# A change to a kernel

A Trainium2 kernel in raw Bass. Each change is traced through the code before it is run; then its result is given, and at the end why.

## The inputs

From the reference program:

~~~python
kernel_name = 'mk_early_fusion_d1_tok_img768_r4_0e612b'
~~~

The reference program's inputs, by name, type and shape:

~~~text
x: float32 [32, 3, 224, 224]
txt: float32 [32, 77, 192]
L0_tok_W: float32 [192, 3, 16, 16]
L0_tok_b: float32 [192]
L0_attn_dw_w: float32 [192, 1, 9]
L0_attn_pw_w: float32 [12, 16, 16]
L0_attn_pw_b: float32 [192]
L0_attn_ak_w: float32 [12, 9, 16]
L0_attn_ak_b: float32 [108]
L0_attn_pt_w: float32 [192, 192]
L0_attn_pt_b: float32 [192]
L0_ffn_Wg: float32 [192, 8]
L0_ffn_W1: float32 [8, 192, 1024]
L0_ffn_W2: float32 [8, 512, 192]
~~~

## The kernel

This version passes the check below. Parts that the changes do not touch are left out, as marked.

~~~python
import numpy as np
import concourse.bass as bass
from concourse import mybir
from contextlib import ExitStack
B, CIN, IMG, PATCH = 32, 3, 224, 16
GRID = IMG // PATCH
CURVE = 16
TI, TT, D = CURVE * CURVE, 77, 192
L = TI + TT
KC = CIN * PATCH * PATCH // 128
H, IPG, K = 12, 16, 9
PAD = (K - 1) // 2
D2 = D - 128
HA = 128 // IPG
HB = H - HA
E, TOPK, HID = 8, 2, 512
# ... lines 17 to 25 left out
BODY, HALF = 8, 3
UNITS = max(2 * k + min((E - k) * -(-TOPK * CAP // CHUNK), (TOPK * N + (E - k) * (CHUNK - 1)) // CHUNK) for k in range(E))
NHALF = UNITS % 2 + E
# ... lines 29 to 34 left out
CT = [128, 128, TT]
ROW = 2 * D + H * K
SEG, R = 32, 11
LROWS = SEG * R + 2 * PAD
GIMG = 128 // SEG
NG = B // GIMG
FULL, RL = L // R, L % R
SLICES = [(0, 6), (6, R)]
NSL = len(SLICES)
WIDE = max(b - a for a, b in SLICES)
PAIRS = [min(2 * n, R - 2) for n in range(-(-R // 2))]
AFTER = sum(r + 2 <= SLICES[0][1] for r in PAIRS)
BIG = 1e30
# ... lines 48 to 53 stand in the diff
def build(nc, x, txt, wpatch, tokb, dw, pw, pwb, akA, akB, akb, ptA, ptB, ptb, wg, wgpair, W1, W2,
          ident, lower, revrank, valid, slotbase, tokid, tiling, out):
    fp32, fp16, i32, u16 = mybir.dt.float32, mybir.dt.float16, mybir.dt.int32, mybir.dt.uint16
    ALU, ACT, AX = mybir.AluOpType, mybir.ActivationFunctionType, mybir.AxisListType
    rows = nc.dram_tensor("token_rows", (B, LROWS, ROW), fp32, kind="Internal").ap()
    xslots = nc.dram_tensor("expert_inputs", (NS + TS, XW), u16, kind="Internal").ap()
    begun = nc.dram_tensor("adds_begun", (2, BODY), i32, kind="Internal").ap()
    def wait(eng, sem, value):
        if isinstance(value, int) and value <= 0:
            return
        eng.wait_ge(sem, value)
    def settled(eng):
        eng.sem_inc(passed, 1)
    top = ExitStack()
    with top:
# ... lines 69 to 72 left out
        sb, _, sem = allocator(top)
# ... lines 74 to 93 left out
        def split_high(act, e, raw):
            if e >= EARLY:
                act.wait_ge(w_low, e - 1)
            nc.scalar.mul(w_all[:, e, 0, :], raw, WSCALE).then_inc(w_high, 1)
        def split_low(dve, e, raw, pieces=1):
            dve.wait_ge(w_high, e + 1)
            for lo in range(0, WROW, WROW // pieces):
                part = slice(lo, lo + WROW // pieces)
                ins = nc.vector.scalar_tensor_tensor(w_all[:, e, 1, part], raw[:, part], WSCALE, w_all[:, e, 0, part],
                                                     ALU.mult, ALU.subtract)
            ins.then_inc(w_low, 1)
        slab_end = slab[0] + E * 2 * WROW * 2
        def in_slab(name, shape):
            size = 4 * int(np.prod(shape[1:]))
            at = slab[0]
            slab[0] += -(-size // 32) * 32
            assert slab[0] <= slab_end
            return nc.alloc_sbuf_tensor_at(name, shape, fp32, offset=at)
# ... lines 112 to 117 left out
        with st:
            sb, pb, sem = allocator(st)
            idn = sb("identity", [128, 128])
            xb = [in_slab(f"patches{u}", [128, 2, KC * TI]) for u in range(2)]
            wp_sb = in_slab("wp_sb", [128, KC, D])
            tokb_sb = sb("tokb_sb", [128, 2 * D])
            dw_sb = sb("dw_sb", [128, 2, K])
            pw_sb = in_slab("pw_sb", [128, 2, 128])
# ... lines 126 to 139 stand in the diff
            rs = sb("rstd", [128, 2, 6])
            tmp6 = sb("tmp6", [128, 2, 6])
            cst = sb("pool_constants", [128, 4, R])
            vx = [sb(f"window_values{b}", [128, (R + 2 * PAD) * D]) for b in range(2)]
            kb = [sb(f"kb{b}", [128, R * H, K]) for b in range(2)]
            hg = [sb(f"hidden_group{b}", [128, R, D]) for b in range(2)]
            xn = sb("group_normed", [128, R, D])
            akb_sb = sb("akb_sb", [128, H * K])
            kmax = sb("kmax", [128, R * H])
            ksum = sb("ksum", [128, R * H])
# ... lines 150 to 155 stand in the diff
            stats2 = sb("stats2", [128, R, 6])
            mv2 = sb("mean_var2", [128, R, 2])
            rs2 = sb("rstd2", [128, 2, R])
# ... lines 159 to 164 left out
            NB = NBODY * BODY
# ... lines 166 to 179 left out
            bankT = [pb(f"bankT{c}") for c in range(2)]
            bankK = [pb(f"bankK{c}") for c in range(2)]
            bankL = [bankK[0], bankK[1], bankH[0]]
            prodL = [w_all[:, 2, u, 0:2 * SLICES[0][1] * D].bitcast(fp32) for u in range(2)]
            bankV = pb("bankV")
            bankN = pb("bankN")
            LG, CN = 256, 448
# ... lines 187 to 194 left out
            row_stored = [sem(f"row_stored{u}") for u in range(2)]
            conv_w_ready = sem("conv_w_ready")
# ... lines 197 to 200 left out
            ln_step, ln2_step = sem("ln_step"), sem("ln2_step")
            cst_set = sem("cst_set")
# ... lines 203 to 208 stand in the diff
            v_evac = sem("v_evac")
            kern_ready = sem("kern_ready")
# ... lines 211 to 225 left out
            idx_ready, scattered, rows_sent = sem("idx_ready"), sem("scattered"), sem("rows_sent")
            h_stored = [sem(f"h_stored{s}") for s in range(NSL)]
# ... lines 228 to 234 stand in the diff
            NCONST = 16 * (len(CONSTS) - NFIRST)
            FILLS = 3
            NFILL = 2 * FILLS
            NQ = len(PAIRS)
            NLN = 4
            LCOLS = [min(512, SLICES[0][1] * D - b * 512) for b in range(len(bankL))]
            STORES = [GIMG + int(lo < RL) for lo, _ in SLICES]
# ... lines 242 to 245 left out
            def last(p):
                return p == NPAIR - 1
            @block.sync
            def _(sp):
# ... lines 250 to 252 left out
                def load_txt(p):
                    u = p % 2
                    wait(sp, row_stored[u], 64 * (p // 2))
                    sp.dma_start(rowb[u][0:TT, 2, :, D:2 * D], txt[2 * p:2 * p + 2, :, :].rearrange("b t d -> t b d"))\
                      .then_inc(txt_loaded[u], 16)
                def store(p):
                    u = p % 2
                    sp.wait_ge(v_evac, 3 * p + 3)
                    sp.wait_ge(kern_evac, 3 * p + 3)
                    for m in range(2):
                        img = rows[2 * p + m:2 * p + m + 1, :, :]
                        sp.dma_start(img[:, PAD:PAD + TI, :].rearrange("b (c p) f -> p (b c) f", p=128),
                                     rowb[u][:, 0:2, m, :]).then_inc(row_stored[u], 16)
                        sp.dma_start(img[:, PAD + TI:PAD + L, :].rearrange("b p f -> p (b f)"),
                                     rowb[u][0:TT, 2, m, :]).then_inc(row_stored[u], 16)
                def load_window(g, u):
                    b = g % 2
                    sp.wait_ge(row_stored[u], 64 * (g + 1))
                    wait(sp, window_done, NSL * (g - 1))
                    for m in range(2 * u, 2 * u + 2):
                        seg = rows[g * GIMG + m:g * GIMG + m + 1, :, :]
                        ps = slice(m * SEG, (m + 1) * SEG)
                        body = seg[:, PAD:PAD + SEG * R, :].rearrange("b (s r) f -> (b s) r f", r=R)
                        sp.dma_start(kb[b][ps, :, :].rearrange("p (r h) k -> p r (h k)", h=H),
                                     body[:, :, 2 * D:ROW]).then_inc(vk_loaded[b], 16)
# ... lines 278 to 293 left out
                def store_slice(g, s):
                    sp.wait_ge(window_done, NSL * g + s + 1)
                    lo, hi = SLICES[s]
# ... lines 297 to 301 left out
                    for m in range(GIMG):
                        sp.dma_start(dst[m:m + 1, 0:FULL * R, :].rearrange("m (s r) d -> (m s) r d", r=R)[:, lo:hi, :],
                                     own[m * SEG:m * SEG + FULL, lo:hi, :]).then_inc(h_stored[s], 16)
# ... lines 305 to 336 left out
                for u in range(2):
                    sp.wait_ge(row_stored[u], 64 * NPAIR // 2)
# ... lines 339 to 347 left out
            def _(pool):
# ... lines 349 to 357 left out
                def layer_norm(mean, var, tmp, res, n, done, at, back=2):
                    TTn = nc.gpsimd.tensor_tensor
                    TTn(tmp[:, 0, :], var, cst[:, 1, 0:n], ALU.add).then_inc(done, 1)
                    pool.wait_ge(done, at + 1)
                    TTn(res[:, 0, :], tmp[:, 0, :], cst[:, 0, 0:n], ALU.pow).then_inc(done, 1)
                    pool.wait_ge(done, at + 2)
                    TTn(tmp[:, 1, :], mean, res[:, 0, :], ALU.mult).then_inc(done, 1)
                    pool.wait_ge(done, at + 3)
                    TTn(res[:, 1, :], tmp[:, 1, :], cst[:, back, 0:n], ALU.mult).then_inc(done, 1)
                def pair_norm(p):
                    pool.wait_ge(var_done, p + 1)
                    wait(pool, qn_ready, p)
                    layer_norm(mean[:, :], var[:, :], tmp6, rs, 6, ln_step, NLN * p, back=3)
                def slice_norm(g, s):
                    ss, n = slice(*SLICES[s]), NSL * g + s
                    pool.wait_ge(aggr2_done, n + 1)
                    wait(pool, xn_ready, n + 1 - NSL)
# ... lines 375 to 382 left out
                def scatter(g, half):
# ... lines 384 to 391 left out
                    if half:
                        pool.wait_ge(scattered, 16 * NSC * (g + 1))
                        pool.sem_inc(rows_sent, 1)
# ... lines 395 to 427 left out
            def _(act):
# ... lines 429 to 445 left out
                def moments(p):
                    u = p % 2
                    act.wait_ge(h_in_rows, 2 * p + 2)
                    act.wait_ge(txt_loaded[u], 16 * (p // 2 + 1))
                    wait(act, ln_step, NLN * p)
                    wait(act, tq_ready, 3 * p - 3)
                    settled(act)
                    def spare(n):
                        return qn[u][:, n // 2, n % 2 * D:(n % 2 + 1) * D]
                    for n in range(6):
                        ins = nc.scalar.activation(spare(n), rowb[u][:, n // 2, n % 2, D:2 * D], ACT.Identity,
                                                   scale=-1 / (D * ROOT), accum_out=mean[:, n:n + 1])
                        if n == 5:
                            ins.then_inc(mean_done, 1)
                        yield
                    act.wait_ge(mean_done, p + 1)
                    for n in range(6):
                        ins = nc.scalar.activation(spare(n), rowb[u][:, n // 2, n % 2, D:2 * D], ACT.Square,
                                                   bias=mean[:, n:n + 1], scale=1 / ROOT, accum_out=var[:, n:n + 1])
                        if n == 5:
                            ins.then_inc(var_done, 1)
                        yield
                def all_of(steps):
                    for _ in steps:
                        pass
                def normalise(p):
                    u = p % 2
                    act.wait_ge(ln_step, NLN * (p + 1))
                    wait(act, tq_ready, 3 * p - 3)
                    for c in (0, 1, 2):
                        for m in range(2):
                            parts = [(0, 0, D)] if m == 0 else [(2 * 128, 0, 128), (D, 128, D2)]
                            for to, ch, n in parts:
                                ins = nc.scalar.activation(
                                    qn[u][:, c, to:to + n], rowb[u][:, c, m, D + ch:D + ch + n], ACT.Identity,
                                    bias=rs[:, 1, 2 * c + m:2 * c + m + 1], scale=rs[:, 0, 2 * c + m:2 * c + m + 1])
                    ins.then_inc(qn_ready, 1)
                def tiles_out(p):
                    u = p % 2
                    for t in range(3):
# ... lines 486 to 492 stand in the diff
                        act.wait_ge(kern_ready, 3 * p + c + 1)
# ... lines 494 to 503 stand in the diff
                    act.wait_ge(ln2_step, NLN * (n + 1))
                    wait(act, xl_ready, n + 1 - NSL)
                    wait(act, tr_ready, NQ * g)
                    for r in range(*SLICES[s]):
                        ins = nc.scalar.activation(xn[:, r, :], hg[g % 2][:, r, :], ACT.Identity,
                                                   bias=rs2[:, 1, r:r + 1], scale=rs2[:, 0, r:r + 1])
                    ins.then_inc(xn_ready, 1)
                def high_parts(g, s):
                    act.wait_ge(xn_ready, NSL * g + s + 1)
                    if s == 0:
                        wait(act, rows_sent, g - 1)
                    ss = slice(*SLICES[s])
                    nc.scalar.copy(xrow16[g % 2][:, ss, 0:D], xn[:, ss, :]).then_inc(xh_ready, 1)
                def routing_out(g, lo, hi, beside=()):
                    for n in range(lo, hi):
                        act.wait_ge(tr_ready, NQ * g + n + 1)
                        if n == 0:
                            wait(act, lg_ready, g)
                        if n > 1:
                            act.wait_ge(routed, (NQ - 1) * g + n - 1)
                        nc.scalar.copy(xTr[n % 2][:, :], bankT[n % 2][:, 0:384]).then_inc(tr_evac, 1)
                        for _ in range(4 if beside else 0):
                            next(beside, None)
# ... lines 527 to 531 left out
                    nc.scalar.activation(ex[:, :], gap[:, :], ACT.Exp).then_inc(ex_ready, 1)
                all_of(moments(0))
                normalise(0)
# ... lines 535 to 545 stand in the diff
                        fill(1)
                    if it:
                        exponentials(it - 1)
                    tiles_out(p + 1)
                    scores_out(p)
# ... lines 551 to 560 stand in the diff
                        fill(2)
                    if not last(p + 1):
                        tiles_out(p + 2)
# ... lines 564 to 571 left out
                routing_out(NG - 2, 0, 3)
                exponentials(NG - 1)
                routing_out(NG - 2, 3, NQ)
# ... lines 575 to 580 left out
                act.wait_ge(tap_summed, K)
                for b, n in enumerate(LCOLS):
                    ins = nc.scalar.copy(hg[(NG - 1) % 2][:, :, :].rearrange("p r d -> p (r d)")[:, b * 512:b * 512 + n],
                                         bankL[b][:, 0:n])
                ins.then_inc(sum_out, 1)
                split_high(act, 2, raw_at(4))
                normalise_slice(NG - 1, 0)
                routing_out(NG - 1, 0, 2)
                high_parts(NG - 1, 0)
                routing_out(NG - 1, 2, AFTER)
                normalise_slice(NG - 1, 1)
                routing_out(NG - 1, AFTER, NQ)
# ... lines 593 to 595 left out
                    split_high(act, e, raw_at(e + 2))
            @block.vector
            def _(dve):
# ... lines 599 to 605 stand in the diff
                V.memset(empty[0], 0)
                V.memset(empty[1], 0)
                V.memset(ones[:, :], 1.0)
                V.memset(base[:, :], 0.0)
                V.memset(zeros, 0.0).then_inc(zeroed, 1)
                def patches_out(p):
                    u = p % 2
                    wait(dve, row_stored[u], 64 * (p // 2))
                    for c in range(2):
                        dve.wait_ge(h_ready, 2 * p + c + 1)
                        V.tensor_tensor(rowb[u][:, c, :, D:2 * D],
                                        bankH[c][:, 0:2 * D].rearrange("p (m d) -> p m d", m=2),
                                        tokb_sb[:, :].rearrange("p (m d) -> p m d", m=2), ALU.add)\
                            .then_inc(h_in_rows, 1)
                def attend(p, t):
                    u = p % 2
# ... lines 622 to 635 stand in the diff
                    counted[0] += 1
                    return counted[0]
                def after(k):
                    dve.wait_ge(step, k)
                def softmax_top(g):
                    own = kb[g % 2]
                    dve.wait_ge(vk_loaded[g % 2], loads(g, 3))
                    kbf = own[:, :, :].rearrange("p (r h) k -> p r (h k)", h=H)
                    a = done(V.tensor_tensor(kbf, kbf, akb_sb[:, :].unsqueeze(1).to_broadcast([128, R, H * K]), ALU.add))
# ... lines 645 to 647 left out
                    V.tensor_tensor(own[:, :, :], own[:, :, :], kmax[:, :].unsqueeze(2).to_broadcast([128, R * H, K]),
                                    ALU.subtract).then_inc(sc_ready, 1)
                def softmax_end(g):
# ... lines 651 to 656 left out
                    V.tensor_tensor(own[:, :, :], own[:, :, :], krec[:, :].unsqueeze(2).to_broadcast([128, R * H, K]),
                                    ALU.mult).then_inc(weights_done, 1)
                    dve.wait_ge(weights_done, g + 1)
                def tap(g, s, k, to):
                    lo, hi = SLICES[s]
# ... lines 662 to 665 left out
                def window(g, s):
                    lo, hi = SLICES[s]
                    acc = hg[g % 2][:, lo:hi, :].rearrange("p a d -> p (a d)")
                    made, added = {}, {}
                    def mult(k):
# ... lines 671 to 688 left out
                def slice_stats(g, s):
                    settled(dve)
                    for r in range(*SLICES[s]):
                        ins = V.bn_stats(stats2[:, r, :], hg[g % 2][:, r, :])
                        if r == SLICES[s][0]:
                            ins.then_inc(window_done, 1)
# ... lines 695 to 697 left out
                    for r in range(*SLICES[s]):
                        ins = V.bn_aggr(mv2[:, r, :], stats2[:, r, :])
                    ins.then_inc(aggr2_done, 1)
                def top_two(g):
# ... lines 702 to 704 left out
                    dve.sem_inc(lg_read, 1)
# ... lines 706 to 725 left out
                    V.tensor_tensor(gap[:, :], m12[:, 1, :], m12[:, 0, :], ALU.subtract).then_inc(gap_ready, 1)
# ... lines 727 to 733 left out
                def offsets(g):
# ... lines 735 to 738 left out
                    dve.sem_inc(pre_read, 1)
                def places(g):
# ... lines 741 to 775 left out
                    wait(dve, rows_sent, g - 1)
# ... lines 777 to 785 left out
                def tile_list():
# ... lines 787 to 793 left out
                    expert, first, row, part_ = (prod[0][:, n * NB:(n + 1) * NB] for n in range(4))
# ... lines 795 to 846 left out
                    d = done(V.tensor_scalar(part_, expert, float(E - 1), None, ALU.min))
# ... lines 848 to 850 left out
                    grouped = part_.rearrange("p (i t) -> p i t", t=BODY)
                    d = done(V.tensor_tensor(grouped, grouped, places8.unsqueeze(1).to_broadcast([128, NBODY, BODY]), ALU.mult))
                    after(max(a, b, r))
                    a = done(V.tensor_tensor(half_row, half_row, half_numbers, ALU.add))
                    r = done(V.tensor_scalar(row, row, float(TS), float(NS), ALU.mult, ALU.min))
                    b = done(V.tensor_tensor(tile_first[:, :], first, unused, ALU.min))
                    after(max(a, d))
                    a = done(V.scalar_tensor_tensor(half_row, own[:, 0:1].to_broadcast([128, NHALF]), 2.0, half_row,
                                                    ALU.mult, ALU.add))
                    d = done(V.tensor_reduce(expert[:, 0:NBODY], grouped, AX.X, ALU.add))
                    after(max(a, r))
                    a = done(V.tensor_scalar(at_halves(row), half_row, float(CHUNK), float(NS), ALU.mult, ALU.min))
                    after(max(a, d))
                    a = done(V.tensor_copy(tile_row[:, :], row))
                    d = done(V.tensor_copy(tile_experts[:, :], expert[:, 0:NBODY]))
                    after(max(a, b, c, d))
# ... lines 867 to 876 stand in the diff
                        while weighted[0] <= g:
                            yield False
                        if g == 0:
                            dve.wait_ge(fill_done, 16 * NFILL)
                        for s in range(NSL):
                            for _ in window(g, s):
# ... lines 883 to 885 left out
                sums = windows()
                def part(n):
# ... lines 888 to 893 stand in the diff
                    if it:
                        patches_out(p + 1)
# ... lines 896 to 898 left out
                    if it > 1:
                        part(2)
                    attend(p, 1)
                    if it:
# ... lines 903 to 912 stand in the diff
                    if not last(p + 1):
                        patches_out(p + 2)
                    part(6)
                    attend(p + 1, 1)
                    part(8)
# ... lines 918 to 924 stand in the diff
                part(2 * NSL * K)
                softmax_top(g)
                softmax_end(g)
                own = window(g, 1)
                for k in range(K):
# ... lines 930 to 939 left out
                    if k >= 1:
                        next(own)
                        next(own)
# ... lines 943 to 956 left out
            def _(pe):
                T_ = nc.tensor
                def patch(p):
                    u = p % 2
                    pe.wait_ge(x_loaded[u], 16 * (p // 2 + 1))
                    for c in range(2):
                        wait(pe, h_in_rows, 2 * p + c - 1)
                        for m in range(2):
                            for kc in range(KC):
                                mm = T_.matmul(bankH[c][:, m * D:(m + 1) * D],
                                               xb[u][:, m, kc * TI + c * 128:kc * TI + c * 128 + 128],
                                               wp_sb[:, kc, :], start=(kc == 0), stop=(kc == KC - 1))
                        mm.then_inc(h_ready, 1)
                def transposes(p):
                    u = p % 2
                    pe.wait_ge(qn_ready, p + 1)
                    for t in range(3):
                        wait(pe, qT_done, 3 * p + t - 1)
                        for c in range(3):
                            T = CT[c]
                            mm = T_.transpose(bankT[(u + t) % 2][:, c * 128:c * 128 + T],
                                              qn[u][0:T, c, TILE_AT[t]:TILE_AT[t] + 128], idn[0:T, 0:T])
                        mm.then_inc(tq_ready, 1)
                def conv(p, t, beside=None, at=()):
# ... lines 981 to 1002 stand in the diff
                    wait(pe, kern_evac, 3 * p + c)
                    if c == 0 and p > 3:
                        if p % 2:
                            pe.wait_ge(lg_read, p // 2 - 1)
                        wait(pe, pre_read, p // 2 - 2)
                    T, n = CT[c], HA * K
                    for t in range(3):
                        mm = T_.matmul(bankN[0:T, t * n:(t + 1) * n], ca[u][:, t, 128 * c:128 * c + T],
                                       (akB_sb if t == 2 else akA_sb)[:, :], start=True, stop=True)
                    mm.then_inc(kern_ready, 1)
                def logits(g, p):
                    pe.wait_ge(qT_done, 3 * min(p + 1, NPAIR))
                    pe.wait_ge(kern_evac, 3 * p)
                    wait(pe, pre_read, g)
                    for n, r in enumerate(PAIRS):
                        have = sum(r + 1 >= hi for _, hi in SLICES) + 1
                        pe.wait_ge(xn_ready, NSL * g + have)
                        if n > 1:
                            pe.wait_ge(tr_evac, NQ * g + n - 1)
                        for i in range(3):
                            mm = T_.transpose(bankT[n % 2][:, i * 128:(i + 1) * 128],
                                              xn[:, r:r + 2, :].rearrange("p r d -> p (r d)")[:, i * 128:(i + 1) * 128],
                                              idn[:, :])
                        mm.then_inc(tr_ready, 1)
# ... lines 1027 to 1029 left out
                    route(g, NQ - 1).then_inc(lg_ready, 1)
                    yield
                def route(g, n):
                    r = PAIRS[n]
                    pe.wait_ge(tr_evac, NQ * g + n + 1)
# ... lines 1035 to 1037 left out
                    mm = T_.matmul(bankN[:, LG + r * E:LG + (r + 2) * E], xTr[n % 2][:, 128:256], wgP[:, :], start=False,
                                   stop=True)
                    if n < NQ - 1:
                        mm.then_inc(routed, 1)
                    return mm
                def counts_before(g):
                    pe.wait_ge(cnt_ready, g + 1)
                    pe.wait_ge(kern_evac, 3 * min(2 * g + 6, NPAIR))
                    T_.matmul(bankN[:, CN:CN + 16], low_sb[:, :], cnt[:, :], start=True, stop=True)
                    T_.matmul(bankN[:, CN + 16:CN + 32], ones[:, 0:128], cnt[:, :], start=True, stop=True)\
# ... lines 1048 to 1054 left out
                pe.wait_ge(conv_w_ready, 1)
                for it in range(NG):
                    p, h = 2 * it, it - 2
                    router = logits(h, p + 1) if it > 1 else None
                    for t in range(3):
                        conv(p, t)
# ... lines 1061 to 1063 left out
                    transposes(p + 1)
                    for c in range(3):
# ... lines 1066 to 1074 stand in the diff
                    if not last(p + 1):
                        transposes(p + 2)
                    for c in range(3):
# ... lines 1078 to 1081 left out
                for _ in logits(h, NPAIR):
# ... lines 1083 to 1087 left out
                for b, n in enumerate(LCOLS):
                    T_.matmul(bankL[b][:, 0:n], idn[:, :], hgf[:, b * 512:b * 512 + n], start=True, stop=False)
                for k in range(K):
                    pe.wait_ge(tap_made, k + 1)
                    for b, n in enumerate(LCOLS):
                        mm = T_.matmul(bankL[b][:, 0:n], idn[:, :], prodL[k % 2][:, b * 512:b * 512 + n],
                                       start=False, stop=(k == K - 1))
                    mm.then_inc(tap_summed, 1)
# ... lines 1096 to 1101 left out
        with st:
            sb, pb, sem = allocator(st)
            NX, NY, NMETA, SPARE = 4, 2, 4, 16
# ... lines 1105 to 1149 left out
            def _(sp):
                def body(i, tiles):
                    for t in range(tiles):
# ... lines 1153 to 1156 left out
                        wait(sp, up_ready, NJ * (n - NX + 1))
# ... lines 1158 to 1160 left out
                        sp.dma_start(xT[b][:, 0:3 * nch * CHUNK].rearrange("p (q s) -> p q s", q=3),
                                     tile[:, 0:META].bitcast(fp16), transpose=True).then_inc(xT_loaded[b], 16)
                        wait(sp, meta_done, n - NX + 1)
# ... lines 1164 to 1169 left out
            def _(pool):
# ... lines 1171 to 1195 left out
            def _(act):
                def body(i, tiles):
                    for t in range(tiles):
# ... lines 1199 to 1204 left out
                        def high(j):
                            act.wait_ge(prod_done, NJ * n + j + 1)
                            if j == 0:
                                wait(act, y_ready, n - 1)
                            nc.scalar.copy(hh[v][:, j, 0:s], hf[j % 2][:, 0:s]).then_inc(hi_done, 1)
                        for j in range(NJ):
                            act.wait_ge(gate_ready, NJ * n + j + 1)
                            wait(act, prod_done, NJ * n + j - 1)
# ... lines 1213 to 1219 left out
            def _(dve):
                V = nc.vector
                def evac_y(i, t):
                    n, v = BODY * i + t, t % 2
                    wait(dve, added[t % NY], adds(t % NY, i, t - NY + 1))
                    dve.wait_ge(y_ready, n + 1)
                    for c in range(chunks(i, t)):
                        last = V.tensor_scalar(yb[t % NY][:, c, :], bankY[v][:, c * D:(c + 1) * D],
                                               wsl[t % NMETA][:, c, :], None, ALU.mult)
                    last.then_inc(y_evac, 1)
                def body(i, tiles):
                    for t in range(tiles):
# ... lines 1232 to 1235 left out
                        wait(dve, added[before % NY], adds(before % NY, i, before + 1))
                        word = slot_meta[b][:, 0:nch, :].bitcast(fp32)
                        V.tensor_copy(meta[t % NMETA][:, 0:nch, :], slot_meta[b][:, 0:nch, :].bitcast(i32)[:, :, 0:1])
                        wait(dve, meta_done, n)
                        V.scalar_tensor_tensor(mine[:, 0:nch, :], word[:, :, 3:4], tile_rank[:, bass.ds(n, 1)], word[:, :, 2:3],
                                               ALU.is_equal, ALU.mult).then_inc(mine_done, 1)
# ... lines 1242 to 1245 left out
                        for j in range(NJ):
                            dve.wait_ge(silu_done, NJ * n + j + 1)
                            dve.wait_ge(up_ready, NJ * n + j + 1)
                            wait(dve, lo_done, NJ * n + j - 1)
# ... lines 1250 to 1265 left out
            def _(pe):
                T_ = nc.tensor
                def up(i, t, at):
# ... lines 1269 to 1275 left out
                    for j in range(NJ):
                        for half, o, ready in ((1, bankG[j % 2][:, 0:s], gate_ready), (0, bankU[j][:, 0:s], up_ready)):
                            if half:
                                wait(pe, silu_done, NJ * n + j - 1)
                            else:
                                wait(pe, prod_done, NJ * (n - 1) + j + 1)
                            lo = half * HID + j * 128
# ... lines 1283 to 1286 left out
                            T_.matmul(o, w(1, F1 + lo), both, start=False, stop=True).then_inc(ready, 1)
                def down(i, t, at):
# ... lines 1289 to 1292 left out
                    wait(pe, y_evac, n - 1)
                    for c in range(chunks(i, t)):
                        cs = slice(c * CHUNK, (c + 1) * CHUNK)
                        o = bankY[v][:, c * D:(c + 1) * D]
                        for j in range(NJ):
                            T_.matmul(o, hh[v][:, j, cs], w(0, j), start=(j == 0), stop=False)
                            T_.matmul(o, hh[v][:, j, cs], w(1, j), start=False, stop=False)
                            mm = T_.matmul(o, hl[v][:, j, cs], w(0, j), start=False, stop=(j == NJ - 1))
# ... lines 1301 to 1303 left out
                def body(i, tiles):
# ... lines 1305 to 1309 left out
                    for t in range(tiles):
                        at = weights_of(experts, t)
# ... lines 1312 to 1331 left out
def _layout(a):
# ... lines 1333 to 1365 left out
    half = (nth % BODY == HALF) & (nth >= BODY) & (nth < BODY * (NHALF + 1))
# ... lines 1367 to 1391 left out
~~~

## The check

Each version is built for the chip and then run in the instruction-level simulator with its race detector on. The run must end, and the outputs must be finite and agree with the reference within bounds. A version can fail by a data race, a semaphore race, a deadlock, NaN or inf, wrong values, a read of memory that it has not written, or a refusal by the build. The simulator fills memory that was never written with NaN and refuses most reads of bytes that still belong to an earlier tile. The race detector takes semaphore waits and drains, with what follows from them, as order. Queue order serves between TensorE's matmuls and transposes, except in the row-tile case below; on another engine it does not order a compute instruction's write after an earlier compute instruction's read, whatever the distance. It also counts as data races, when nothing orders them, two engines on one PSUM bank and 32-partition quadrant, reads included; two matmuls from different row tiles of one tiling mode into one bank and quadrant; and two Pool instructions in which different Q7 cores both read or both write the same 16 partitions, the cores being counted from each operand's start partition. A wait on an engine's compute instruction covers its earlier compute instructions. Most reads of SBUF or PSUM bytes last written under another tensor's name are refused, padding included.

## Change 1, to the kernel above

~~~diff
--- before.py
+++ after.py
@@ -48,6 +48,7 @@
 LOB, LOA, META = D, D + D2, 2 * D
 XW = META + 8
 WSCALE = 64.0
+CSCALE = 256.0
 F1, NJ = 2 * HID, HID // 128
 EARLY, MIDDLE = 3, 5
 WROW = 2 * F1 + NJ * D
@@ -126,14 +127,16 @@
             pwb_sb = sb("pwb_sb", [128, 2])
             akA_sb = in_slab("akA_sb", [128, HA * K])
             akB_sb = in_slab("akB_sb", [128, 2 * HB * K])
-            ptA_sb = in_slab("ptA_sb", [128, D])
-            ptB_sb = sb("ptB_sb", [128, 2 * D])
-            ptb_sb = sb("ptb_sb", [128, 2 * D])
-            conv_w = in_slab("conv_w", [128, 2, K, 128])
+            pt16 = sb("value_weights", [128, 2, 3 * D], fp16)
+            bias16 = sb("value_bias", [96, 2 * D], fp16)
+            pick = sb("bias_rows", [96, 128], fp16)
+            conv_w = in_slab("conv_w", [128, 2, K * 128])[:, :, :].rearrange("p t f -> p (t f)").bitcast(fp16)\
+                .rearrange("p (t s k c) -> p t s k c", t=2, s=2, c=128)
             rowb = [in_slab(f"rowbuf{u}", [128, 3, 2, ROW]) for u in range(2)]
             qn = [in_slab(f"normed{u}", [128, 3, 2 * D]) for u in range(2)]
             TILE_AT = [0, 2 * 128, 128]
-            qT = [in_slab(f"normedT{u}", [128, 3, L + 2 * PAD]) for u in range(2)]
+            qT = [in_slab(f"normedT{u}", [128, 3, L + 2 * PAD])[:, :, :].rearrange("p t f -> p (t f)").bitcast(fp16)
+                  .rearrange("p (s t f) -> p s t f", s=2, t=3) for u in range(2)]
             ca = [in_slab(f"conv_attn{u}", [128, 3, L]) for u in range(2)]
             mean = sb("scaled_minus_mean", [128, 6])
             var = sb("variance", [128, 6])
@@ -150,6 +153,9 @@
             krec = sb("krec", [128, R * H])
             prod = [sb(f"prod{n}", [128, WIDE * D]) for n in range(2)]
             zeros = kb[0][:, :, :].rearrange("p a k -> p (a k)")[:, 0:ROW]
+            conv32 = vx[1][:, 0:2 * K * 128].rearrange("p (t k c) -> p t k c", t=2, k=K)
+            pt32 = vx[1][:, 2 * K * 128:2 * K * 128 + 3 * D]
+            ptb32 = vx[1][:, 2 * K * 128 + 3 * D:2 * K * 128 + 5 * D]
             EMPTY = FILL_ROWS * XW // 2
             raw0 = vx[(NG - 2) % 2][:, 0:WROW]
             empty = [prod[v][:, 0:EMPTY].bitcast(u16).rearrange("p (j f) -> p j f", f=XW) for v in range(2)]
@@ -203,6 +209,7 @@
             qn_ready = sem("qn_ready")
             tq_ready = sem("tq_ready")
             qT_done = sem("qT_done")
+            low_done = sem("low_done")
             key_ready = sem("key_ready")
             ca_done = sem("ca_done")
             v_ready = sem("v_ready")
@@ -228,7 +235,7 @@
             block = st.enter_context(nc.Block())
             CONSTS = [(idn[:, :], ident), (wp_sb[:, :, :], wpatch), (tokb_sb[:, :], tokb), (dw_sb[:, :, :], dw),
                       (pw_sb[:, :, :], pw), (pwb_sb[:, :], pwb), (akA_sb[:, :], akA), (akB_sb[:, :], akB),
-                      (ptA_sb[:, :], ptA), (ptB_sb[:, :], ptB), (ptb_sb[:, :], ptb),
+                      (pt32[:, 0:D], ptA), (pt32[:, D:3 * D], ptB), (ptb32, ptb),
                       (akb_sb[:, :], akb), (wgA[:, :], wg[0:128, :]), (wgP[:, :], wgpair), (wgC[:, :], wg[D2:D, :]), (low_sb[:, :], lower),
                       (rev[:, :], revrank), (val[:, :], valid), (sbase[:, :], slotbase), (tid[:, :], tokid), (tl[:, :], tiling)]
             NFIRST = 3
@@ -486,7 +493,15 @@
                         act.wait_ge(tq_ready, 3 * p + t + 1)
                         if t == 0:
                             wait(act, ca_done, 3 * p - 3)
-                        nc.scalar.copy(qT[u][:, t, PAD:PAD + L], bankT[(u + t) % 2][:, 0:L]).then_inc(qT_done, 1)
+                        nc.scalar.copy(qT[u][:, 0, t, PAD:PAD + L], bankT[(u + t) % 2][:, 0:L])
+                        nc.scalar.copy(ca[u][:, t, :], bankT[(u + t) % 2][:, 0:L]).then_inc(qT_done, 1)
+                def values_out(p, t):
+                    u, T = p % 2, CT[t]
+                    act.wait_ge(v_ready, 3 * p + t + 1)
+                    if t == 0:
+                        wait(act, row_stored[u], 64 * (p // 2))
+                    nc.scalar.mul(rowb[u][0:T, t, :, 0:D], bankV[0:T, 0:2 * D].rearrange("p (m d) -> p m d", m=2),
+                                  1 / CSCALE).then_inc(v_evac, 1)
                 def scores_out(p):
                     u = p % 2
                     for c in range(3):
@@ -494,10 +509,10 @@
                         if c == 0:
                             wait(act, row_stored[u], 64 * (p // 2))
                         T = CT[c]
-                        nc.scalar.copy(rowb[u][0:T, c, :, 2 * D:2 * D + HA * K],
-                                       bankN[0:T, 0:2 * HA * K].rearrange("p (m k) -> p m k", m=2))
-                        nc.scalar.copy(rowb[u][0:T, c, :, 2 * D + HA * K:ROW],
-                                       bankN[0:T, 2 * HA * K:2 * H * K].rearrange("p (m k) -> p m k", m=2))\
+                        nc.scalar.mul(rowb[u][0:T, c, :, 2 * D:2 * D + HA * K],
+                                      bankN[0:T, 0:2 * HA * K].rearrange("p (m k) -> p m k", m=2), 1 / CSCALE)
+                        nc.scalar.mul(rowb[u][0:T, c, :, 2 * D + HA * K:ROW],
+                                      bankN[0:T, 2 * HA * K:2 * H * K].rearrange("p (m k) -> p m k", m=2), 1 / CSCALE)\
                           .then_inc(kern_evac, 1)
                 def normalise_slice(g, s):
                     n = NSL * g + s
@@ -535,11 +550,25 @@
                 tiles_out(0)
                 for it in range(NG):
                     p = 2 * it
-                    all_of(moments(p + 1))
+                    second = moments(p + 1)
+                    if it:
+                        values_out(p, 0)
+                    for _ in range(6):
+                        next(second)
+                    if it:
+                        values_out(p, 1)
+                    all_of(second)
                     if it > 1:
                         normalise_slice(it - 2, 0)
+                    if it == 0:
+                        normalise(1)
+                        values_out(0, 0)
+                        values_out(0, 1)
+                    values_out(p, 2)
+                    if it > 1:
                         high_parts(it - 2, 0)
-                    normalise(p + 1)
+                    if it:
+                        normalise(p + 1)
                     if it == 0:
                         act.wait_ge(empty_set, 2)
                         fill(0)
@@ -551,10 +580,15 @@
                     if it > 1:
                         normalise_slice(it - 2, 1)
                     following = () if last(p + 1) else moments(p + 2)
+                    values_out(p + 1, 0)
                     if it > 1:
-                        routing_out(it - 2, 0, NQ, following)
+                        routing_out(it - 2, 0, 3, following)
+                        values_out(p + 1, 1)
+                        routing_out(it - 2, 3, NQ, following)
                     else:
                         all_of(following)
+                        values_out(p + 1, 1)
+                    values_out(p + 1, 2)
                     if not last(p + 1):
                         normalise(p + 2)
                     if it == 0:
@@ -599,7 +633,7 @@
                 V = nc.vector
                 V.memset(fulls[:, :, :], 0.0)
                 for u in range(2):
-                    V.memset(qT[u][:, :, :], 0.0)
+                    V.memset(qT[u][:, :, :, :], 0.0)
                     V.memset(rowb[u][:, 2, :, D:2 * D], 0.0)
                 for n in range(2):
                     V.memset(xrow[n][:, :, META:XW], 0)
@@ -622,14 +656,14 @@
                     dve.wait_ge(key_ready, 3 * p + t + 1)
                     wait(dve, kern_ready, 3 * p - 3)
                     V.scalar_tensor_tensor(ca[u][:, t, :], bankK[(u + t) % 2][:, 0:L],
-                                           pwb_sb[:, t // 2:t // 2 + 1], qT[u][:, t, PAD:PAD + L],
+                                           pwb_sb[:, t // 2:t // 2 + 1], ca[u][:, t, :],
                                            ALU.add, ALU.mult).then_inc(ca_done, 1)
-                    T = CT[t]
-                    dve.wait_ge(v_ready, 3 * p + t + 1)
-                    V.tensor_tensor(rowb[u][0:T, t, :, 0:D],
-                                    bankV[0:T, 0:2 * D].rearrange("p (m d) -> p m d", m=2),
-                                    ptb_sb[0:T, :].rearrange("p (m d) -> p m d", m=2), ALU.add)\
-                        .then_inc(v_evac, 1)
+                def low_tiles(p):
+                    u = p % 2
+                    dve.wait_ge(qT_done, 3 * p + 3)
+                    wait(dve, v_ready, 3 * p - 3)
+                    V.tensor_tensor(qT[u][:, 1, :, PAD:PAD + L], ca[u][:, :, :], qT[u][:, 0, :, PAD:PAD + L],
+                                    ALU.subtract).then_inc(low_done, 1)
                 counted = [0]
                 def done(ins):
                     ins.then_inc(step, 1)
@@ -867,10 +901,36 @@
                 dve.wait_ge(first_loaded, 16 * NFIRST)
                 patches_out(0)
                 dve.wait_ge(const_loaded, NCONST)
+                b = done(V.memset(pick[:, :], 0.0))
+                a = done(V.tensor_scalar(pw_sb[:, :, :], pw_sb[:, :, :], CSCALE, None, ALU.mult))
+                after(a)
+                for n in range(3):
+                    V.memset(pick[32 * n:32 * n + 1, :], 1.0)
                 for t in range(2):
-                    for k in range(K):
-                        ins = V.tensor_scalar(conv_w[:, t, k, :], pw_sb[:, t, :], dw_sb[:, t, k:k + 1], None, ALU.mult)
-                ins.then_inc(conv_w_ready, 1)
+                    a = done(V.tensor_tensor(conv32[:, t, :, :], pw_sb[:, t, :].unsqueeze(1).to_broadcast([128, K, 128]),
+                                             dw_sb[:, t, :].unsqueeze(2).to_broadcast([128, K, 128]), ALU.mult))
+                b = done(V.tensor_scalar(pt32, pt32, CSCALE, None, ALU.mult))
+                c = done(V.tensor_scalar(ptb32, ptb32, CSCALE, None, ALU.mult))
+                done(V.tensor_scalar(pwb_sb[:, :], pwb_sb[:, :], CSCALE, None, ALU.mult))
+                after(max(a, b, c))
+                for t in range(2):
+                    a = done(V.tensor_copy(conv_w[:, t, 0, :, :], conv32[:, t, :, :]))
+                b = done(V.tensor_copy(pt16[:, 0, :], pt32))
+                c = done(V.tensor_copy(bias16[:, :], ptb32[0:96, :]))
+                after(max(a, b, c))
+                for t in range(2):
+                    V.tensor_tensor(conv_w[:, t, 1, :, :], conv32[:, t, :, :], conv_w[:, t, 0, :, :], ALU.subtract)
+                V.tensor_tensor(pt16[:, 1, :], pt32, pt16[:, 0, :], ALU.subtract)
+                for n in range(1, 3):
+                    for m in range(n, 3):
+                        ps = slice(32 * m, 32 * m + 32)
+                        c = done(V.tensor_tensor(ptb32[ps, :], ptb32[ps, :], bias16[ps, :], ALU.subtract))
+                    after(c)
+                    for m in range(n, 3):
+                        ps = slice(32 * m, 32 * m + 32)
+                        c = done(V.tensor_copy(bias16[ps, :], ptb32[ps, :]))
+                    after(c)
+                dve.sem_inc(conv_w_ready, 1)
                 weighted = [0]
                 def windows():
                     for g in range(NG - 1):
@@ -888,6 +948,7 @@
                     while n and next(sums, False):
                         n -= 1
                 patches_out(1)
+                low_tiles(0)
                 for it in range(NG):
                     p, g, h = 2 * it, it - 1, it - 2
                     attend(p, 0)
@@ -903,10 +964,14 @@
                         softmax_top(g)
                     attend(p, 2)
                     if it > 1:
-                        part(14)
+                        part(9)
+                        low_tiles(p + 1)
+                        part(5)
                     if it:
                         softmax_end(g)
                         weighted[0] = it
+                    if it < 2:
+                        low_tiles(p + 1)
                     if it == 1:
                         part(12)
                     attend(p + 1, 0)
@@ -918,7 +983,10 @@
                     attend(p + 1, 2)
                     if it > 1:
                         top_two(h)
-                    part(9 if it > 1 else 15)
+                    part(6 if it > 1 else 10)
+                    if not last(p + 1):
+                        low_tiles(p + 2)
+                    part(3 if it > 1 else 5)
                 g, h = NG - 1, NG - 2
                 offsets(h - 1)
                 places(h - 1)
@@ -981,22 +1049,31 @@
                     u = p % 2
                     pe.wait_ge(qT_done, 3 * p + t + 1)
                     wait(pe, ca_done, 3 * p + t - 1)
-                    for k in range(K):
-                        mm = T_.matmul(bankK[(u + t) % 2][:, 0:L], conv_w[:, t // 2, k, :],
-                                       qT[u][:, t, k:k + L], start=(k == 0), stop=(k == K - 1))
-                        if k == K - 1:
-                            mm.then_inc(key_ready, 1)
-                        if k in at:
-                            next(beside)
+                    n = 0
+                    for part_, half in ((0, 0), (1, 0), (0, 1)):
+                        if half:
+                            pe.wait_ge(low_done, p + 1)
+                        for k in range(K):
+                            mm = T_.matmul(bankK[(u + t) % 2][:, 0:L], conv_w[:, t // 2, part_, k, :],
+                                           qT[u][:, half, t, k:k + L], start=(n == 0), stop=(n == 3 * K - 1))
+                            if n == 3 * K - 1:
+                                mm.then_inc(key_ready, 1)
+                            if n in at:
+                                next(beside)
+                            n += 1
                 def values(p, c):
                     u = p % 2
                     pe.wait_ge(qT_done, 3 * p + 3)
                     wait(pe, v_evac, 3 * p + c)
                     T, lo = CT[c], PAD + 128 * c
-                    T_.matmul(bankV[0:T, 0:D], qT[u][:, 0, lo:lo + T], ptA_sb[:, :], start=True, stop=False)
-                    T_.matmul(bankV[0:T, D:2 * D], qT[u][:, 1, lo:lo + T], ptA_sb[:, :], start=False, stop=False)
-                    T_.matmul(bankV[0:T, 0:2 * D], qT[u][:, 2, lo:lo + T], ptB_sb[:, :], start=False, stop=True)\
-                      .then_inc(v_ready, 1)
+                    T_.matmul(bankV[0:T, 0:2 * D], pick[:, 0:T], bias16[:, :], start=True, stop=False)
+                    for half, parts in ((0, (0, 1)), (1, (0,))):
+                        for t, cols, ws in ((0, slice(0, D), slice(0, D)), (1, slice(D, 2 * D), slice(0, D)),
+                                            (2, slice(0, 2 * D), slice(D, 3 * D))):
+                            for part_ in parts:
+                                mm = T_.matmul(bankV[0:T, cols], qT[u][:, half, t, lo:lo + T], pt16[:, part_, ws],
+                                               start=False, stop=(half == 1 and t == 2))
+                    mm.then_inc(v_ready, 1)
                 def scores(p, c):
                     u = p % 2
                     pe.wait_ge(ca_done, 3 * p + 3)
@@ -1066,9 +1143,9 @@
                         scores(p, c)
                     conv(p + 1, 0)
                     values(p + 1, 0)
-                    conv(p + 1, 1, router, (1, 3, 5) if it > 1 else ())
+                    conv(p + 1, 1, router, (4, 13, 22) if it > 1 else ())
                     values(p + 1, 1)
-                    conv(p + 1, 2, router, (1, 3, 5, 7) if it > 1 else ())
+                    conv(p + 1, 2, router, (2, 10, 18, 26) if it > 1 else ())
                     values(p + 1, 2)
                     if p + 3 < NPAIR:
                         patch(p + 3)
~~~

### Trace

1. The hunks, in order.
- CSCALE = 256.
- `ptA_sb`, `ptB_sb`, `ptb_sb` give way to `pt16`, `bias16`, `pick`. `conv_w` and `qT` become fp16 views with a high/low axis.
- `conv32`, `pt32`, `ptb32` are views in `vx[1]`. Semaphore `low_done` is new. Three CONSTS targets move.
- `tiles_out` copies into `qT` high and `ca`. `values_out` puts the bankV evacuation on ScalarE. `scores_out` divides by 256.
- The ScalarE loop is reordered. The qT memset is 4-D. `attend` works in place on `ca`, and `low_tiles` is new.
- Weight preparation is rewritten, `low_tiles` calls are placed, and `part` counts are split.
- `conv` has 27 matmuls, `values` has a bias matmul plus 9, and the router slots move.

2. Shapes. `conv_w` has 2·9·128 = 2304 fp32, so 4608 fp16 = 2·2·9·128. `qT` has 3·341 = 1023 fp32, so 2046 fp16 = 2·3·341. `vx[1]` has 19·192 = 3648 floats, and the views end at 2304 + 960 = 3264. Odd window starts are 2-byte aligned, as the Trainium skill's SBUF page allows for bf16/fp16.

3. Space. Removed outside the slab: 1536 + 1536 = 3072 bytes. Added: 2304 + 768 + 256 = 3328. Growth is 256 bytes, and the slab's own content shrinks by 768. The full total cannot be formed, since allocations are left out.

4. Does the slab shift break `prodL`? `w_all` expert 2 spans 22528 to 33792, and `prodL[1]` spans 28160 to 32768. `conv_w` now starts at 30784 instead of 31552. Its last PE reader is conv(15, 2), whose `key_ready` VectorE awaits in `attend` before the tail taps. The xb offsets are unchanged.

5. Does a window load overwrite `vx[1]` too soon? The first user is g = 1. The printed `sp.wait_ge(row_stored[u], 64 * (g + 1))` follows stores that wait for `v_evac`, hence `v_ready`, hence `conv_w_ready`, hence the preparation. `raw0` is `vx[(8-2)%2]` = vx[0]. The names agree, as these are views of one tensor.

6. Weight preparation. pw is scaled, then `after(a)`. conv32, pt32, ptb32 and pwb follow, then `after(max(a, b, c))`. The high copies come next, again awaited, then the low differences. Bias loop: n = 1 subtracts the high part on partitions 32..95 and copies the rest, waiting between. n = 2 does partitions 64..95. Rows 0, 32 and 64 thus hold three parts, exactly the rows where `pick` is 1. The last `after(c)` covers all earlier VectorE writes, then `sem_inc(conv_w_ready, 1)`. The unawaited `pwb_sb` scaling is covered as well.

7. Arithmetic. conv sums high·high + low·high + high·low, leaving out about 2^-22. The key is 256 times too large and pwb is scaled likewise, so `ca` is 256 times and `scores_out` undoes it. Values and bias are both scaled by 256, then multiplied by 1 / CSCALE. Column map: `pt16` 0:D is ptA and D:3D is ptB, as `ws` uses them.

8. PSUM in `values`. The bias matmul has start=True over all 384 columns. The nine others use start=False and so add. K = 96 starts at partition 0 in one queue, so no second row tile appears. All have one bank and one writer. VectorE no longer reads bankV; ScalarE does after `v_ready`, and PE returns after `v_evac >= 3p+c`.

9. Does ScalarE overwrite `ca[u]` or `qT[u]` while the pair p-2 readers run? `wait(act, ca_done, 3 * p - 3)` closes attend(p-2) and, through low_done and key_ready, low_tiles(p-2). PE readers values(p-2) and scores(p-2) stand before transposes(p) on PE, provided the left-out second half calls scores(p+1) after transposes(p+2), as the printed loop `for c in range(3)` suggests. `tq_ready >= 3p+t+1` covers them; TensorE matmuls complete in program order per the Trainium skill's TensorE page.

10. low_tiles(p) writes `qT` low. Its old readers are conv(p-2) and values(p-2), and `wait(dve, v_ready, 3 * p - 3)` covers both. It reads `ca` after `qT_done >= 3p+3`, and the increment sits on the second of the two ScalarE copies. attend(p, t) overwrites `ca` only after `key_ready`, whose matmul waited for `low_done >= p+1`. The zero pads come from the memset, ordered through `h_in_rows` and `qT_done`.

11. Did removing VectorE's `v_ready` wait expose rowb? ScalarE waits `row_stored[u]` at 64·(p//2) before columns 0:D. `store` waits for `v_evac` 3p+3. patches_out touches other columns and has its own wait.

12. Deadlock, first trip. ScalarE: tiles_out(0), moments(1) (h_in_rows 4, from patches_out(1), issued before low_tiles(0)), normalise(1), values_out(0,0). PE conv(0,0) needs low_done 1, which needs qT_done 3: available. values(0,1) needs v_evac 1; conv(0,2) needs ca_done 1 from attend(0,0). transposes(1) follows values(0,2), then tiles_out(1) gives qT_done 6 for low_tiles(1). conv(1,0) needs ca_done 2 and low_done 2.

13. End of the first trip. values_out(1,0) precedes moments(2), so values(1,1) has v_evac 4. moments(2) needs patches_out(2), after attend(1,0), with row_stored[0] 64 from pair 0. Then values_out(1,1), values_out(1,2), normalise(2), tiles_out(2), and low_tiles(2) gets qT_done 9.

14. Middle trip, it = 3, p = 6. values_out(6,0) needs low_done 7, from low_tiles(6) at the end of it = 2. Six steps of moments(7) need patches_out(7), which follows attend(6,0). normalise_slice(1,0) needs slice 0 of group 1: it = 2 gave 6+8+6+3 = 23 parts against 19 per slice. low_tiles(7) stands after part(9), at 34 of 38. tiles_out(7) precedes `normalise_slice(it - 2, 1)`, so slice 1 is not needed for it. `exponentials` precedes tiles_out(7) and its body is left out; softmax_top has run by then.

15. Router. NQ = 6, so seven steps fall as 3 + 4. The third, in conv(p+1, 1), needs at most evacuations 1 and 2. ScalarE does routing 0..2, then values_out(p+1, 1). The fourth step needs the third evacuation, already given. The remaining routings run inside conv(p+1, 2), before values(p+1, 2). v_evac 3(p+1)+2 comes from values_out(p+1, 1). No cycle. moments gets up to 24 calls and needs 13.

16. Last trip, p = 14: `following` is an empty tuple, so no moments(p + 2) run. values_out(15,0..2) are all issued, v_evac reaches 48, and low_tiles(16) is skipped by `last`.

17. Forecast. No fault follows from the printed lines. Remaining risks are the 256 bytes and left-out Pool and VectorE waits around the new blocking `low_tiles`. The riskiest access is ScalarE's write of `ca[u]` for pair p, closed by `wait(act, ca_done, 3 * p - 3)` together with `act.wait_ge(tq_ready, 3 * p + t + 1)`. A pass is expected.

Verdict before the run: it passes the check (chance of passing: 80 in 100).

### Result

The version passed the check.

## Why change 1 passed

A near version failed with a data race:

~~~text
RaceCondition: Single-core race (core 0)
WRITE(bias_rows) without proper synchronization with prior op WRITE(bias_rows) which is DVE instruction #8, but this WRITE is only synchronized with DVE instructions through #0.
Prior Instruction I-2689 : DVE Memset out=[dt.uint32@bias_rows_set:[[64, 96], [1, 64]]] mode=Const constant=0 
Current Instruction I-2690 : DVE Memset out=[dt.float16@bias_rows_set:[[128, 1], [1, 128]]] mode=Const constant=15360 
~~~

From that version to this one:

~~~diff
--- before.py
+++ after.py
@@ -638,7 +638,4 @@
                 for n in range(2):
                     V.memset(xrow[n][:, :, META:XW], 0)
-                V.memset(pick[:, :], 0.0)
-                for n in range(3):
-                    V.memset(pick[32 * n:32 * n + 1, :], 1.0)
                 V.memset(empty[0], 0)
                 V.memset(empty[1], 0)
@@ -905,6 +902,9 @@
                 patches_out(0)
                 dve.wait_ge(const_loaded, NCONST)
+                b = done(V.memset(pick[:, :], 0.0))
                 a = done(V.tensor_scalar(pw_sb[:, :, :], pw_sb[:, :, :], CSCALE, None, ALU.mult))
                 after(a)
+                for n in range(3):
+                    V.memset(pick[32 * n:32 * n + 1, :], 1.0)
                 for t in range(2):
                     a = done(V.tensor_tensor(conv32[:, t, :, :], pw_sb[:, t, :].unsqueeze(1).to_broadcast([128, K, 128]),
~~~

The easiest place to break was the preparation of `pick`. It is zeroed over 96 partitions, and rows 0, 32 and 64 are then rewritten with 1.0 on the same engine. Here `b = done(V.memset(pick[:, :], 0.0))` comes before the scaling of `pw_sb`, and `after(a)` stands between that scaling and the three row memsets. `a` is the step count right after `b`, and a wait on a compute instruction covers the engine's earlier compute instructions, so the zeroing is ordered too.

The near version had the zeroing and the row memsets back to back with no wait. Counting from `fulls`, the two `qT`/`rowb` pairs and the two `xrow` memsets, the zeroing is the eighth VectorE memset, which matches "DVE instruction #8". I-2689 clears 96 partitions as 64 uint32 words and I-2690 writes 128 fp16 ones in one partition, synchronized only "through #0".

The rule comes from the message: overlapping writes on VectorE need a wait or an explicit drain, not only queue order. The Trainium skill measures a stale same-engine read after write. Harm on the chip is not run and unclear.

The matmul in `values` reads `pick` after `conv_w_ready`, which is raised behind later waits.

The trace in hindsight. The forecast was right. Step 6 was closest, but it named only `after(a)` behind the `pw` scaling and never tested the zeroing of `pick` against its row memsets, so the near version's fault was not ruled out. Step 9 reaches a true order but sets a condition that is not needed, "provided the left-out second half calls scores(p+1) after transposes(p+2)": scores(p-2) precedes transposes(p) on PE whichever of those two comes first, as it is issued in an earlier half or trip. Step 15 is off by one in "needs 13": `moments` has twelve yields with nothing after the last, so twelve calls issue all its work and a thirteenth only ends the generator; this changes nothing in the outcome. Steps 5, 14 and 15 rested partly on left-out lines: the `vx` load, other VectorE parts, and the router's seven steps. The pass settles, for the simulator, the doubts on space and on the unseen waits around `low_tiles`. The recounts 3328 bytes, 30784, 34 of 38 and 48 hold.

To carry over. When a change adds a fill of a buffer on VectorE followed by a partial overwrite of it, check for a semaphore wait or an explicit drain between the two writes, and, for a wait, that its count reaches the fill.
